# Prefetching the QKV phase's weights, biases and first x tiles during the setup phase, and moving the modulation arithmetic into the weight-quantisation loop

A Trainium2 kernel in raw Bass, reviewed for correctness before it was run.

## The reference

~~~python
import numpy as np
import jax
import jax.numpy as jnp
def _softmax(x, axis=-1):
    return jax.nn.softmax(x, axis=axis)
def _gelu(x):
    return jax.nn.gelu(x, approximate=True)
def _silu(x):
    return jax.nn.silu(x)
def _sigmoid(x):
    return jax.nn.sigmoid(x)
def _layernorm(x, axis=-1, eps=1e-05):
    m = jnp.mean(x, axis=axis, keepdims=True)
    v = jnp.var(x, axis=axis, keepdims=True)
    return (x - m) / jnp.sqrt(v + eps)
def _scatter_add(tgt, idx, src, axis=0):
    return tgt.at[idx].add(src)
def _segment_sum(src, seg, n):
    return jax.ops.segment_sum(src, seg, n)
kernel_name = 'mk_adaln_d1_jaxref_r4_285edd'
def setup_inputs(seed: int=0):
    np.random.seed(seed)
    _w = jnp.asarray
    def _L0_attn_setup():
        import jax, jax.numpy as jnp
        import numpy as np
        N_HEAD = 16
        key = jax.random.key(seed)
        k1, k2, k3, k4, k5 = jax.random.split(key, 5)
        B, T, C = (4, 512, 256)
        x = jax.random.normal(k1, (B, T, C), dtype=jnp.float32)
        w_attn = jax.random.normal(k2, (C, 3 * C), dtype=jnp.float32) * C ** (-0.5)
        b_attn = jax.random.normal(k3, (3 * C,), dtype=jnp.float32) * 0.02
        w_proj = jax.random.normal(k4, (C, C), dtype=jnp.float32) * C ** (-0.5)
        b_proj = jax.random.normal(k5, (C,), dtype=jnp.float32) * 0.02
        return {'x': x, 'w_attn': w_attn, 'b_attn': b_attn, 'w_proj': w_proj, 'b_proj': b_proj}
    _L0_attn_in = _L0_attn_setup()
    def _L0_ffn_setup():
        import jax, jax.numpy as jnp
        import numpy as np
        BLOCK = 16
        _GRID = jnp.array([0.0, 0.5, 1.0, 1.5, 2.0, 3.0, 4.0, 6.0], dtype=jnp.float32)
        _MID = jnp.array([0.25, 0.75, 1.25, 1.75, 2.5, 3.5, 5.0], dtype=jnp.float32)
        def fp4_quant_dequant(x):
            shape = x.shape
            xb = x.reshape(shape[:-1] + (shape[-1] // BLOCK, BLOCK))
            scale = jnp.max(jnp.abs(xb), axis=-1, keepdims=True) / 6.0
            scale = jnp.maximum(scale, jnp.float32(1e-12))
            xn = xb / scale
            idx = jnp.searchsorted(_MID, jnp.abs(xn))
            q = _GRID[idx] * jnp.sign(xn) * scale
            return q.reshape(shape)
        def fp4_linear(x, w):
            xq = fp4_quant_dequant(x)
            wq = fp4_quant_dequant(w)
            return jnp.einsum('bsk,nk->bsn', xq, wq)
        key = jax.random.key(seed)
        k1, k2, k3, k4 = jax.random.split(key, 4)
        H, I = (256, 704)
        x = jax.random.normal(k1, (4, 1024, H), dtype=jnp.float32)
        w_gate = jax.random.normal(k2, (I, H), dtype=jnp.float32) * 0.02
        w_up = jax.random.normal(k3, (I, H), dtype=jnp.float32) * 0.02
        w_down = jax.random.normal(k4, (H, I), dtype=jnp.float32) * 0.02
        return {'x': x, 'w_gate': w_gate, 'w_up': w_up, 'w_down': w_down}
    _L0_ffn_in = _L0_ffn_setup()
    _L0_c = _w((lambda *s: np.random.randn(*s).astype(np.float32) * 0.05)(2, 256))
    _L0_wmod = _w((lambda *s: np.random.randn(*s).astype(np.float32) * 0.05)(256, 6 * 256) * 256 ** (-0.5))
    _d = {'L0_attn_x': _L0_attn_in['x'], 'L0_attn_w_attn': _L0_attn_in['w_attn'], 'L0_attn_b_attn': _L0_attn_in['b_attn'], 'L0_attn_w_proj': _L0_attn_in['w_proj'], 'L0_attn_b_proj': _L0_attn_in['b_proj'], 'L0_ffn_w_gate': _L0_ffn_in['w_gate'], 'L0_ffn_w_up': _L0_ffn_in['w_up'], 'L0_ffn_w_down': _L0_ffn_in['w_down'], 'L0_c': _L0_c, 'L0_wmod': _L0_wmod}
    _x0 = _d['L0_attn_x']
    _d['L0_attn_x'] = jax.random.normal(jax.random.fold_in(jax.random.key(seed), 1), (2, 2048, 256), dtype=_x0.dtype)
    del _x0
    return _d
def reference(L0_attn_x, L0_attn_w_attn, L0_attn_b_attn, L0_attn_w_proj, L0_attn_b_proj, L0_ffn_w_gate, L0_ffn_w_up, L0_ffn_w_down, L0_c, L0_wmod):
    def _L0_attn_ref(x, w_attn, b_attn, w_proj, b_proj):
        import jax, jax.numpy as jnp
        import numpy as np
        N_HEAD = 16
        B, T, C = x.shape
        H = N_HEAD
        hd = C // H
        qkv = x @ w_attn + b_attn
        q, k, v = jnp.split(qkv, 3, axis=-1)
        q = q.reshape(B, T, H, hd).transpose(0, 2, 1, 3)
        k = k.reshape(B, T, H, hd).transpose(0, 2, 1, 3)
        v = v.reshape(B, T, H, hd).transpose(0, 2, 1, 3)
        att = jnp.einsum('bhqd,bhkd->bhqk', q, k) * hd ** (-0.5)
        causal = jnp.tril(jnp.ones((T, T), dtype=bool))
        att = jnp.where(causal[None, None], att, jnp.float32(-jnp.inf))
        att = jax.nn.softmax(att, axis=-1)
        y = jnp.einsum('bhqk,bhkd->bhqd', att, v)
        y = y.transpose(0, 2, 1, 3).reshape(B, T, C)
        return y @ w_proj + b_proj
    def _L0_ffn_ref(x, w_gate, w_up, w_down):
        import jax, jax.numpy as jnp
        import numpy as np
        BLOCK = 16
        _GRID = jnp.array([0.0, 0.5, 1.0, 1.5, 2.0, 3.0, 4.0, 6.0], dtype=jnp.float32)
        _MID = jnp.array([0.25, 0.75, 1.25, 1.75, 2.5, 3.5, 5.0], dtype=jnp.float32)
        def fp4_quant_dequant(x):
            shape = x.shape
            xb = x.reshape(shape[:-1] + (shape[-1] // BLOCK, BLOCK))
            scale = jnp.max(jnp.abs(xb), axis=-1, keepdims=True) / 6.0
            scale = jnp.maximum(scale, jnp.float32(1e-12))
            xn = xb / scale
            idx = jnp.searchsorted(_MID, jnp.abs(xn))
            q = _GRID[idx] * jnp.sign(xn) * scale
            return q.reshape(shape)
        def fp4_linear(x, w):
            xq = fp4_quant_dequant(x)
            wq = fp4_quant_dequant(w)
            return jnp.einsum('bsk,nk->bsn', xq, wq)
        gate = fp4_linear(x, w_gate)
        y = fp4_linear(x, w_up)
        h = jax.nn.silu(gate) * y
        return fp4_linear(h, w_down)
    x = L0_attn_x
    mod = (_silu(L0_c) @ L0_wmod).reshape(L0_c.shape[0], 6, 1, -1)
    sa, ca, ga, sb, cb, gb = (mod[:, 0], mod[:, 1], mod[:, 2], mod[:, 3], mod[:, 4], mod[:, 5])
    ga = (2 * (ga >= 0) - 1) * jnp.maximum(jnp.abs(ga), 0.25)
    gb = (2 * (gb >= 0) - 1) * jnp.maximum(jnp.abs(gb), 0.25)
    h = _layernorm(x, axis=-1) * (1 + ca) + sa
    x = x + ga * _L0_attn_ref(h, L0_attn_w_attn, L0_attn_b_attn, L0_attn_w_proj, L0_attn_b_proj)
    h = _layernorm(x, axis=-1) * (1 + cb) + sb
    x = x + gb * _L0_ffn_ref(h, L0_ffn_w_gate, L0_ffn_w_up, L0_ffn_w_down)
    return x
_drawn_inputs = setup_inputs
def setup_inputs(seed=0):
    import zlib
    import numpy as np
    out = dict(_drawn_inputs(seed))
    spreads = {}
    factors = {'L0_attn_b_attn': 8.0,
     'L0_attn_b_proj': 8.0,
     'L0_ffn_w_gate': 7.74,
     'L0_ffn_w_up': 7.386,
     'L0_ffn_w_down': 7.325}
    for name, (base, spread) in spreads.items():
        noise = np.random.default_rng([zlib.crc32(name.encode()), seed]).standard_normal(out[name].shape)
        drawn = base * np.exp(spread * noise) if base else spread * noise
        out[name] = jnp.asarray(drawn.astype(out[name].dtype))
    for name, factor in factors.items():
        out[name] = (out[name] * factor).astype(out[name].dtype)
    return out
~~~

## The kernel before

This version passed the check below.

Parts that the change does not touch are left out, as marked.

~~~python
from contextlib import ExitStack
import concourse.bass as bass
from concourse import mybir
F32 = mybir.dt.float32
BF16 = mybir.dt.bfloat16
U32 = mybir.dt.uint32
ALU = mybir.AluOpType
ACT = mybir.ActivationFunctionType
AX = mybir.AxisListType
P = 128
B, T, C = 2, 2048, 256
H = 16
HD = C // H
I = 704
QB = 16
NT = T // P
GT = 512
NG = T // GT
CT = C // P
QUAD = 4
NQUAD = B * H // QUAD
QC = QUAD * HD
EPS = 1e-5
NEG = -3.0e38
IW = [P] * (I // P) + [I % P]
WR = 88
WA = I // WR
TERMS = [(0, 0), (0, 1), (1, 0), (1, 1), (0, 2), (2, 0)]
KR = HD * len(TERMS)
KRM = KR + 3
BUFS = 3
DOWN = 2.0 ** -22
TIES_DOWN = DOWN * (1.0 - 2.0 ** -21)
BELOW = 1.0 - 2.0 ** -16
def need(eng, sem, value):
    if isinstance(value, int) and value < 1:
        return
    eng.wait_ge(sem, value)
def wait_apart(eng, sem, value, passed):
    if isinstance(value, int):
        return need(eng, sem, value)
    eng.wait_ge(sem, value)
    eng.sem_inc(passed, 1)
class Chain:
    def __init__(self, eng, sem, base=0):
        self.eng, self.sem, self.base, self.n = eng, sem, base, 0
    def __call__(self, ins, passed=None):
        ins.then_inc(self.sem, 1)
        self.n += 1
        if passed is not None:
            wait_apart(self.eng, self.sem, self.base + self.n, passed)
        else:
            self.eng.wait_ge(self.sem, self.base + self.n)
def block_kernel(nc, x, w_attn, b_attn, w_proj, b_proj, w_gate, w_up, w_down, c, wmod, out):
    qs_dram = nc.dram_tensor("q_parts", [3, B * C, T], BF16, kind="Internal").ap()
    ks_dram = nc.dram_tensor("k_parts", [3, B * C, T], BF16, kind="Internal").ap()
    v_dram = nc.dram_tensor("v_quads", [NQUAD, T, QC], F32, kind="Internal").ap()
    y_dram = nc.dram_tensor("y_quads", [NQUAD, T, QC], F32, kind="Internal").ap()
    neg_dram = nc.dram_tensor("neg_rows_dram", [NG, 3, QUAD, GT // P, P], BF16, kind="Internal").ap()
    with ExitStack() as keep:
        def sb(name, shape, dt=F32):
            return keep.enter_context(nc.sbuf_tensor(name, shape, dt))
        kept = dict(
            identf=sb("identf", [P, P]), identb=sb("identb", [P, P], BF16),
            mask_q=sb("mask_q", [P, P], BF16),
            mod=sb("mod", [P, B, 6, C]),
            wproj=sb("wproj", [P, CT, C]), bproj=sb("bproj", [P, C]),
            wgT=sb("wgT", [P, CT, I]), wuT=sb("wuT", [P, CT, I]), wdT=sb("wdT", [P, len(IW), C]),
            nhalf=sb("nhalf", [P, 4]),
            qk_in=[keep.enter_context(nc.semaphore(f"qk_in{j}")) for j in range(2)],
            banks=keep.enter_context(nc.psum_tensor("banks", [P, 8, 512], F32)),
        )
        setup_phase(nc, kept, w_proj, b_proj, w_gate, w_up, w_down, c, wmod)
        with ExitStack() as ring:
            kept["q_in"] = ring.enter_context(nc.sbuf_tensor("q_in", [KRM, BUFS * QUAD, T], BF16))
            kept["k_in"] = ring.enter_context(nc.sbuf_tensor("k_in", [KRM, BUFS * QUAD, T], BF16))
            qkv_phase(nc, kept, x, w_attn, b_attn, qs_dram, ks_dram, v_dram)
            attention_phase(nc, kept, qs_dram, ks_dram, v_dram, y_dram, neg_dram)
        ffn_phase(nc, kept, x, y_dram, out)
def quant_scale(dve, chain, src, tiles, nb):
    chain(dve.tensor_reduce(tiles["am"][:, 0:nb], src.rearrange("p (a b) -> p a b", b=QB), AX.X, ALU.max,
                            apply_absolute_value=True))
    chain(dve.tensor_scalar(tiles["am"][:, 0:nb], tiles["am"][:, 0:nb], 1.0 / 6.0, 1e-12, ALU.mult, ALU.max))
    chain(dve.tensor_scalar(tiles["back"][:, 0:nb], tiles["am"][:, 0:nb], -1.0 / DOWN, None, ALU.mult))
    return dve.reciprocal(tiles["inv"][:, 0:nb], tiles["am"][:, 0:nb])
def quant_normalise(pool, src, tiles, nb):
    return pool.tensor_tensor(tiles["xn"][:, 0:nb * QB].rearrange("p (a b) -> p a b", b=QB),
                              src.rearrange("p (a b) -> p a b", b=QB),
                              tiles["inv"][:, 0:nb].unsqueeze(2).to_broadcast([src.shape[0], nb, QB]), ALU.mult)
def quant_magic(act, tiles, n):
    act.activation(tiles["big"][:, 0:n], tiles["xn"][:, 0:n], ACT.Abs, scale=BELOW)
    return act.activation(tiles["xk"][:, 0:n], tiles["xn"][:, 0:n], ACT.Copy, scale=TIES_DOWN)
def quant_round(dve, chain, tiles, n):
    big, xk = tiles["big"][:, 0:n], tiles["xk"][:, 0:n]
    chain(dve.scalar_tensor_tensor(out=xk, in0=big, scalar=1.5, in1=xk, op0=ALU.max, op1=ALU.add))
    return dve.scalar_tensor_tensor(out=xk, in0=big, scalar=1.5, in1=xk, op0=ALU.max, op1=ALU.subtract)
def quant_back(pool, dst, tiles, nb):
    return pool.tensor_tensor(dst.rearrange("p (a b) -> p a b", b=QB),
                              tiles["xk"][:, 0:nb * QB].rearrange("p (a b) -> p a b", b=QB),
                              tiles["back"][:, 0:nb].unsqueeze(2).to_broadcast([dst.shape[0], nb, QB]), ALU.mult)
class Rows:
    def __init__(self, tiles, rows):
        self.tiles, self.rows = tiles, rows
    def __getitem__(self, name):
        return self.tiles[name][0:self.rows, :]
def setup_phase(nc, kept, w_proj, b_proj, w_gate, w_up, w_down, c, wmod):
    banks, identf, mod = kept["banks"], kept["identf"], kept["mod"]
    with ExitStack() as ctx:
        def sb(name, shape, dt=F32):
            return ctx.enter_context(nc.sbuf_tensor(name, shape, dt))
        def sem(name):
            return ctx.enter_context(nc.semaphore(name))
        passed = sem("passed")
        wg, wu = sb("wg", [WR, WA, C]), sb("wu", [WR, WA, C])
        wd = sb("wd", [P, CT, I])
        wm = sb("wm", [P, CT, 6 * C])
        cc, ec, sc = sb("cc", [P, CT, B]), sb("ec", [P, CT, B]), sb("sc", [P, CT, B])
        brow, ones = sb("brow", [1, C]), sb("ones", [1, P])
        flip = sb("flip", [P, B, C])
        scratch = [{k: sb(f"{k}{i}", [P, n]) for k, n in
                    (("am", 64), ("inv", 64), ("back", 64), ("xn", 1024), ("big", 1024), ("xk", 1024))}
# ... lines 122 to 127 left out
        for w, wT, first in ((wg, kept["wgT"], 0), (wu, kept["wuT"], 2)):
            for a in range(2):
                for k in range(CT):
                    src = [(w[:, half * a + j, k * P:(k + 1) * P], j * WR, WR) for j in range(half)]
                    moves.append((first + a, P, src, half * WR, wT[:, k, half * WR * a:half * WR * (a + 1)]))
        for m in range(CT):
            full = len(IW) - 1
            src = [(wd[:, m, k * P:(k + 1) * P], k * P, P) for k in range(4)]
            moves.append((4 + m, P, src, 512, kept["wdT"][:, 0:4, m * P:(m + 1) * P]))
            moves.append((4 + m, P, [(wd[:, m, 4 * P:5 * P], 0, P)], P, kept["wdT"][:, 4, m * P:(m + 1) * P]))
            moves.append((4 + m, IW[full], [(wd[:, m, full * P:I], 0, P)], P,
                          kept["wdT"][0:IW[full], full, m * P:(m + 1) * P]))
        loaded_mod, loaded_w, loaded_misc = sem("loaded_mod"), sem("loaded_w"), sem("loaded_misc")
        zeroed, idents, consts = sem("zeroed"), sem("idents"), sem("consts")
        c_exp, c_silu = sem("c_exp"), sem("c_silu")
        mod_mm, mod_copied, bias_mm = sem("mod_mm"), sem("mod_copied"), sem("bias_mm")
        dve_own, pool_own = sem("dve_own"), sem("pool_own")
        scaled, normed, magic, rounded, quantised = (sem(n) for n in
                                                     ("scaled", "normed", "magic", "rounded", "quantised"))
        wt_mm, wt_copied = sem("wt_mm"), sem("wt_copied")
        block = ctx.enter_context(nc.Block())
        @block.sync
        def _(sp):
            sp.dma_start(wm[:], wmod.rearrange("(t p) n -> p t n", p=P)).then_inc(loaded_mod, 16)
            sp.dma_start(wg[:], w_gate.rearrange("(a p) c -> p a c", p=WR)).then_inc(loaded_w, 16)
            sp.dma_start(wu[:], w_up.rearrange("(a p) c -> p a c", p=WR)).then_inc(loaded_w, 16)
            sp.dma_start(wd[:], w_down.rearrange("(m p) i -> p m i", p=P)).then_inc(loaded_w, 16)
            sp.dma_start(kept["wproj"][:], w_proj.rearrange("(t p) n -> p t n", p=P)).then_inc(loaded_misc, 16)
            sp.dma_start(brow[:], b_proj.rearrange("(a n) -> a n", a=1)).then_inc(loaded_misc, 16)
            sp.wait_ge(loaded_misc, 32)
        @block.gpsimd
        def _(pool):
            for t, v in ((identf, 0.0), (kept["identb"], 0.0), (kept["mask_q"], 0.0)):
                pool.memset(t[:], v).then_inc(zeroed, 1)
            pool.memset(kept["nhalf"][:], -0.5).then_inc(consts, 1)
            pool.memset(ones[:], 1.0).then_inc(consts, 1)
            pool.wait_ge(zeroed, 3)
            for t in (identf, kept["identb"]):
                pool.affine_select(out=t[:], in_=t[:], compare_op=ALU.not_equal, fill=1.0, base=0,
                                   pattern=[[-1, P]], channel_multiplier=1).then_inc(idents, 1)
            pool.affine_select(out=kept["mask_q"][:], in_=kept["mask_q"][:], compare_op=ALU.is_ge, fill=NEG, base=0,
                               pattern=[[-1, P]], channel_multiplier=1).then_inc(idents, 1)
            n = len(pieces)
            for i in range(n + 2):
                if i < n:
                    rows, src = pieces[i]
                    pool.wait_ge(scaled, i + 1)
                    need(pool, magic, i - 2)
                    quant_normalise(pool, src, Rows(scratch[i % 3], rows), src.shape[1] // QB).then_inc(normed, 1)
                if i >= 2:
                    rows, src = pieces[i - 2]
                    pool.wait_ge(rounded, i - 1)
                    quant_back(pool, src, Rows(scratch[(i - 2) % 3], rows), src.shape[1] // QB)\
                        .then_inc(quantised, 1)
        @block.scalar
        def _(act):
            act.dma_start(cc[:, 0, :], c[:, 0:P].rearrange("b p -> p b"), allow_slow_non_contiguous=True)\
               .then_inc(loaded_mod, 16)
            act.dma_start(cc[:, 1, :], c[:, P:C].rearrange("b p -> p b"), allow_slow_non_contiguous=True)\
               .then_inc(loaded_mod, 16)
            act.wait_ge(loaded_mod, 48)
            act.activation(ec[:], cc[:], ACT.Exp, scale=-1.0).then_inc(c_exp, 1)
            for i, (rows, src) in enumerate(pieces):
                act.wait_ge(normed, i + 1)
                need(act, rounded, i - 2)
                need(act, quantised, i - 2)
                quant_magic(act, Rows(scratch[i % 3], rows), src.shape[1]).then_inc(magic, 1)
                if i < 2:
                    for k in range(3):
                        act.wait_ge(mod_mm, 3 * i + k + 1)
                        act.activation(mod[:, i, 2 * k:2 * k + 2, :].rearrange("p a c -> p (a c)"),
                                       banks[:, k, :], ACT.Copy).then_inc(mod_copied, 1)
            for i, (_, rows, _, width, dst) in enumerate(moves):
                act.wait_ge(wt_mm, i + 1)
                src = banks[0:rows, 4 + i % 4, 0:width]
                if dst.ndim == 3:
                    src = src.rearrange("p (k n) -> p k n", n=P)
                act.activation(dst, src, ACT.Copy).then_inc(wt_copied, 1)
        @block.vector
        def _(dve):
            chain = Chain(dve, dve_own)
            dve.wait_ge(c_exp, 1)
            chain(dve.tensor_scalar(ec[:], ec[:], 1.0, None, ALU.add))
            chain(dve.reciprocal(ec[:], ec[:]))
            dve.tensor_tensor(sc[:], cc[:], ec[:], ALU.mult).then_inc(c_silu, 1)
            dve.wait_ge(loaded_w, 48)
            n = len(pieces)
            for i in range(n + 1):
                if i < n:
                    rows, src = pieces[i]
                    need(dve, quantised, i - 2)
                    quant_scale(dve, chain, src, Rows(scratch[i % 3], rows), src.shape[1] // QB)\
                        .then_inc(scaled, 1)
                if i >= 1:
                    rows, src = pieces[i - 1]
                    dve.wait_ge(magic, i)
                    quant_round(dve, chain, Rows(scratch[(i - 1) % 3], rows), src.shape[1]).then_inc(rounded, 1)
            dve.wait_ge(mod_copied, 6)
            for k in (1, 4):
                dve.tensor_scalar(mod[:, :, k, :], mod[:, :, k, :], 1.0, None, ALU.add)
            for k in (2, 5):
                chain(dve.tensor_scalar(flip[:], mod[:, :, k, :], 0.0, 2.0, ALU.is_ge, ALU.mult))
                chain(dve.scalar_tensor_tensor(out=mod[:, :, k, :], in0=mod[:, :, k, :], scalar=-1.0,
                                               in1=mod[:, :, k, :], op0=ALU.mult, op1=ALU.max))
                chain(dve.tensor_scalar(mod[:, :, k, :], mod[:, :, k, :], 0.25, None, ALU.max))
                chain(dve.scalar_tensor_tensor(out=mod[:, :, k, :], in0=flip[:], scalar=1.0, in1=mod[:, :, k, :],
                                               op0=ALU.subtract, op1=ALU.mult))
            dve.wait_ge(bias_mm, 1)
            chain(dve.tensor_copy(kept["bproj"][:], banks[:, 3, 0:C]))
        @block.tensor
        def _(pe):
            pe.wait_ge(c_silu, 1)
            pe.wait_ge(loaded_mod, 48)
            for b in range(B):
                for k in range(3):
                    need(pe, mod_copied, 3 * b - 2 + k)
                    for t in range(CT):
                        mm = pe.matmul(banks[:, k, :], sc[:, t, b:b + 1].to_broadcast([P, P]),
                                       wm[:, t, k * 512:(k + 1) * 512], start=(t == 0), stop=(t == CT - 1))
                    mm.then_inc(mod_mm, 1)
            pe.wait_ge(loaded_misc, 32)
            pe.wait_ge(consts, 2)
            pe.matmul(banks[:, 3, 0:C], ones[:], brow[:], start=True, stop=True).then_inc(bias_mm, 1)
            pe.wait_ge(idents, 3)
            for i, (piece, rows, sources, _, _) in enumerate(moves):
                pe.wait_ge(quantised, piece + 1)
                need(pe, wt_copied, i - 3)
                for src, at, w in sources:
                    t = pe.transpose(banks[0:rows, 4 + i % 4, at:at + w], src, identf[0:w, 0:w])
                t.then_inc(wt_mm, 1)
def qkv_phase(nc, kept, x, w_attn, b_attn, qs_dram, ks_dram, v_dram):
    banks, identf, mod = kept["banks"], kept["identf"], kept["mod"]
    TG = GT // P
    M = 2 * CT
    ORDER = [("first", 0), ("first", 1), ("rest", 0), ("first", 2), ("rest", 1), ("first", 3), ("rest", 2), ("rest", 3)]
    with ExitStack() as ctx:
        def sb(name, shape, dt=F32):
            return ctx.enter_context(nc.sbuf_tensor(name, shape, dt))
        def sem(name):
            return ctx.enter_context(nc.semaphore(name))
        passed = sem("passed")
        wa = sb("wa", [P, CT, 3 * C])
        bqk, brow, ones, bv = sb("bqk", [P, M]), sb("bvrow", [1, C]), sb("ones1", [1, P]), sb("bv", [P, C])
        xg = sb("xg", [P, B, TG, C])
        hn = sb("hn", [P, TG, C])
        stats, mv, rstd = sb("stats", [P, TG, 6]), sb("mv", [P, B, TG, 2]), sb("rstd", [P, B, TG])
        hT = sb("hT", [P, B, CT, GT])
        full = sb("full", [P, M, GT])
        rest = sb("rest", [P, M, GT])
        parts = sb("parts", [P, B, M, 3, GT], BF16)
        vs = sb("vs", [P, B, TG, C])
        w_in, consts, bias_mm, bias_ok = sem("w_in"), sem("consts1"), sem("bias_mm1"), sem("bias_ok")
        x_in = [sem(f"x_in{b}") for b in range(B)]
        dve_own, pool_own = sem("dve_own1"), sem("pool_own1")
        moments, rstd_ok, h_ok, hT_mm, hT_ok = (sem(n) for n in ("moments", "rstd_ok", "h_ok", "hT_mm", "hT_ok"))
        qk_mm, first_ok, rest_ok, second_ok, third_ok = (sem(n) for n in
                                                         ("qk_mm", "first_ok", "rest_ok", "second_ok", "third_ok"))
        v_mm, v_ok = sem("v_mm"), sem("v_ok")
        parts_out = [sem(f"parts_out{b}") for b in range(B)]
        v_out = [sem(f"v_out{b}") for b in range(B)]
        block = ctx.enter_context(nc.Block())
        def load(eng, i, b):
            src = x[b, bass.ds(i * GT, GT), :].rearrange("(t p) c -> p t c", p=P)
            eng.dma_start(xg[:, b, :, :], src).then_inc(x_in[b], 16)
        def units(eng, unit):
            for n in range(B):
                unit(n, 0, n)
            with eng.Fori(1, NG - 1) as i:
                for b in range(B):
                    unit(2 * i + b, i, b)
            for b in range(B):
                unit(2 * (NG - 1) + b, NG - 1, b)
        @block.sync
        def _(sp):
            for b in range(B):
                load(sp, 0, b)
            sp.dma_start(wa[:], w_attn.rearrange("(t p) n -> p t n", p=P)).then_inc(w_in, 16)
            sp.dma_start(brow[:], b_attn[2 * C:3 * C].rearrange("(a n) -> a n", a=1)).then_inc(w_in, 16)
            sp.dma_start(bqk[:], b_attn[0:2 * C].rearrange("(m p) -> p m", p=P),
                         allow_slow_non_contiguous=True).then_inc(w_in, 16)
            def unit(n, i, b):
                if isinstance(n, int) and n == B * NG - 1:
                    sp.wait_ge(parts_out[0], 16 * M * NG)
                    load_quad(sp, kept, qs_dram, ks_dram, 0, 0, which=(0,))
                for m in range(M):
                    sp.wait_ge(third_ok, M * n + m + 1)
                    dram = qs_dram if m < CT else ks_dram
                    row = b * C + (m % CT) * P
                    sp.dma_start(dram[:, row:row + P, bass.ds(i * GT, GT)].rearrange("t p n -> p t n"),
                                 parts[:, b, m, :, :]).then_inc(parts_out[b], 16)
                sp.wait_ge(v_ok, 2 * n + 2)
                for t in range(TG):
                    sp.dma_start(v_dram[b * NG:(b + 1) * NG, bass.ds(i * GT + t * P, P), :].rearrange("g p d -> p g d"),
                                 vs[:, b, t, :].rearrange("p (g d) -> p g d", d=QC)).then_inc(v_out[b], 16)
            units(sp, unit)
            load_quad(sp, kept, qs_dram, ks_dram, 0, 0, which=(1,))
            for b in range(B):
                sp.wait_ge(parts_out[b], 16 * M * NG)
                sp.wait_ge(v_out[b], 16 * TG * NG)
        @block.gpsimd
        def _(pool):
            pool.memset(ones[:], 1.0).then_inc(consts, 1)
            def unit(n, i, b):
                wait_apart(pool, moments, n + 1, passed)
                pool.tensor_scalar(rstd[:, b, :], mv[:, b, :, 1], EPS, None, ALU.add).then_inc(pool_own, 1)
                pool.wait_ge(pool_own, n + 1)
                pool.tensor_tensor(rstd[:, b, :], rstd[:, b, :], kept["nhalf"][:], ALU.pow).then_inc(rstd_ok, 1)
            units(pool, unit)
        @block.vector
        def _(dve):
            dve.wait_ge(bias_mm, 1)
            dve.tensor_copy(bv[:], banks[:, 0, 0:C]).then_inc(bias_ok, 1)
            OWN = 3
            def take_moments(n, i, b):
                chain = Chain(dve, dve_own, OWN * n)
                dve.wait_ge(x_in[b], 16 * (i + 1))
                for t in range(TG):
                    ins = dve.bn_stats(stats[:, t, :], xg[:, b, t, :])
                chain(ins, passed=passed)
                for t in range(TG):
                    ins = dve.bn_aggr(mv[:, b, t, :], stats[:, t, :])
                ins.then_inc(moments, 1)
            def normalise(n, b):
                chain = Chain(dve, dve_own, OWN * n + 1)
                dve.wait_ge(rstd_ok, n + 1)
                need(dve, hT_mm, n)
                for t in range(TG):
                    ins = dve.tensor_scalar(hn[:, t, :], xg[:, b, t, :], mv[:, b, t, 0:1], rstd[:, b, t:t + 1],
                                            ALU.subtract, ALU.mult)
                chain(ins)
                bc = [mod[:, b, k, :].unsqueeze(1).to_broadcast([P, TG, C]) for k in (1, 0)]
                chain(dve.tensor_tensor(hn[:], hn[:], bc[0], ALU.mult))
                dve.tensor_tensor(hn[:], hn[:], bc[1], ALU.add).then_inc(h_ok, 1)
            def unit(n, i, b):
                if not isinstance(n, int) or n < B * NG - 1:
# ... lines 363 to 365 left out
                for what, m in ORDER:
                    if what == "first":
                        dve.wait_ge(first_ok, M * n + m + 1)
                        if m == 0:
                            need(dve, third_ok, M * n)
                        dve.tensor_tensor(rest[:, m, :], full[:, m, :], parts[:, b, m, 0, :], ALU.subtract)\
                           .then_inc(rest_ok, 1)
                    else:
                        dve.wait_ge(second_ok, M * n + m + 1)
                        dve.tensor_tensor(parts[:, b, m, 2, :], rest[:, m, :], parts[:, b, m, 1, :],
                                          ALU.subtract).then_inc(third_ok, 1)
                need(dve, v_out[b], 16 * TG * i)
                for j in range(2):
                    dve.wait_ge(v_mm, 2 * n + j + 1)
                    dve.tensor_tensor(vs[:, b, 2 * j:2 * j + 2, :], banks[:, 6 + j, :].rearrange("p (t c) -> p t c", c=C),
                                      bv[:].unsqueeze(1).to_broadcast([P, 2, C]), ALU.add).then_inc(v_ok, 1)
            take_moments(0, 0, 0)
            normalise(0, 0)
            take_moments(1, 0, 1)
            units(dve, unit)
        @block.scalar
        def _(act):
            act.wait_ge(w_in, 48)
            act.mul(bqk[:, 0:CT], bqk[:, 0:CT], HD ** -0.5).then_inc(bias_ok, 1)
            act.wait_ge(bias_ok, 2)
            def turn_h(n, b):
                act.wait_ge(hT_mm, n + 1)
                need(act, v_mm, 2 * n - 2)
                act.activation(hT[:, b, :, :], banks[:, 0:2, :], ACT.Copy).then_inc(hT_ok, 1)
            def unit(n, i, b):
                if not isinstance(n, int) or n < B * NG - 2:
                    act.wait_ge(h_ok, n + 1)
                    load(act, i + 1, b)
                for what, m in ORDER:
                    if what == "first":
                        act.wait_ge(qk_mm, M * n + m + 1)
                        if m == 0:
                            need(act, rest_ok, M * n)
                            need(act, parts_out[b], 16 * M * i)
                        s = HD ** -0.5 if m < CT else 1.0
                        act.activation(full[:, m, :], banks[:, 2 + m, :], ACT.Identity, bias=bqk[:, m:m + 1], scale=s)
                        act.activation(parts[:, b, m, 0, :], banks[:, 2 + m, :], ACT.Identity,
                                       bias=bqk[:, m:m + 1], scale=s).then_inc(first_ok, 1)
                    else:
                        act.wait_ge(rest_ok, M * n + m + 1)
                        act.activation(parts[:, b, m, 1, :], rest[:, m, :], ACT.Copy).then_inc(second_ok, 1)
                    if (what, m) == ("first", 2) and (not isinstance(n, int) or n < B * NG - 1):
                        turn_h(n + 1, 1 - b)
# ... lines 414 to 416 left out
        def _(pe):
            pe.wait_ge(w_in, 48)
            pe.wait_ge(consts, 1)
            pe.matmul(banks[:, 0, 0:C], ones[:], brow[:], start=True, stop=True).then_inc(bias_mm, 1)
            pe.wait_ge(bias_ok, 2)
            def turn_h(n):
                pe.wait_ge(h_ok, n + 1)
                need(pe, hT_ok, n)
                for t in range(TG):
                    for k in range(CT):
                        tr = pe.transpose(banks[:, k, t * P:(t + 1) * P], hn[:, t, k * P:(k + 1) * P], identf[:])
                tr.then_inc(hT_mm, 1)
            def unit(n, i, b):
                pe.wait_ge(hT_ok, n + 1)
                for m in range(M):
# ... lines 432 to 434 left out
                    for k in range(CT):
                        mm = pe.matmul(banks[:, 2 + m, :], wa[:, k, m * P:(m + 1) * P], hT[:, b, k, :],
                                       start=(k == 0), stop=(k == CT - 1))
                    mm.then_inc(qk_mm, 1)
# ... lines 439 to 447 left out
            units(pe, unit)
def load_quad(sp, kept, qs_dram, ks_dram, G, place, which=(0, 1)):
    for j in which:
        lo, hi = [(0, GT), (GT, T)][j]
# ... lines 452 to 456 left out
STEPS = [(qb, kt) for qb in range(NG) for kt in range((qb + 1) * GT // P)]
UNITS = []
# ... lines 459 to 464 left out
NS, NU, NP = len(STEPS), len(UNITS), 2 * len(STEPS)
MAX_FROM, MAX_TO = 1, 39
SLOTS = 4
# ... lines 468 to 495 left out
OWN_MAX = 4
EVENTS = NU + 2 * NG
# ... lines 498 to 505 left out
def attention_phase(nc, kept, qs_dram, ks_dram, v_dram, y_dram, neg_dram):
    banks, identf, identb = kept["banks"], kept["identf"], kept["identb"]
    with ExitStack() as ctx:
        def sb(name, shape, dt=F32):
            return ctx.enter_context(nc.sbuf_tensor(name, shape, dt))
        def sem(name):
            return ctx.enter_context(nc.semaphore(name))
# ... lines 513 to 525 left out
        RING = {False: [4, 5, 7], True: [4, 5, 7, 0, 1, 2, 3]}
# ... lines 527 to 538 left out
        def load_v(sp, G):
            need(sp, v_ok, G)
            sp.dma_start(v_stage[:].rearrange("p t h d -> p t (h d)"),
                         v_dram[bass.ds(G, 1), :, :].rearrange("g (t p) c -> p (g t) c", p=P)).then_inc(v_here, 16)
        def ring(G, kind):
            banks_of, n = RING[kind == "maxima"], 0
# ... lines 545 to 640 left out
        def finish_y(dve, chain, G, qb, event_no, bank):
# ... lines 642 to 646 left out
            dve.tensor_tensor(ys[:, qb % 2, :, :, :], o[:, :, :, 0:HD],
                              rsum[:].unsqueeze(3).to_broadcast([P, 4, QUAD, HD]), ALU.mult).then_inc(ring_read, 1)
        def vector_part(dve, G, buf, kind):
            chain = Chain(dve, dve_own, links(G))
            for _, _, (what, i), n, bank in ring(G, kind):
                if what == "unit":
# ... lines 653 to 657 left out
                    if i + 1 == NU or UNITS[i + 1][0] != qb:
# ... lines 659 to 664 left out
                        chain(dve.tensor_copy(neg3[:, 1, :], rem[:]))
                        dve.tensor_tensor(neg3[:, 2, :], rem[:], neg3[:, 1, :], ALU.subtract).then_inc(neg_ok, 1)
                elif what == "max":
                    dve.wait_ge(neg_turned, NG * (G + 1) + i + 1)
# ... lines 669 to 681 left out
        def scalar_part(act, G, kind):
            for s, (qb, kt) in enumerate(STEPS):
# ... lines 684 to 690 left out
                if s and kt == 0:
                    take_o(act, G, qb - 1)
        def quads(eng, body):
            body(0, 0, "first")
            with eng.Fori(0, (NQUAD - 2) // BUFS) as i:
# ... lines 696 to 698 left out
        LAST = NQUAD - 1
# ... lines 700 to 712 left out
        def _(pool):
            for i in range(BUFS):
                pool.memset(v_in[i][:, :, :, HD:2 * HD], 1.0).then_inc(consts, 1)
            pool.wait_ge(consts, BUFS)
            pool.memset(k_in[KR:KRM, :, :], 1.0).then_inc(consts, 1)
            pool.wait_ge(consts, BUFS + 1)
            def spread(G, buf):
                need(pool, pv_mm, NS * (G - 1))
# ... lines 721 to 745 left out
        def _(pe):
            tensor_part(pe, -1, BUFS - 1, "maxima")
            pe.wait_ge(consts, BUFS + 1)
            pe.wait_ge(ring_read, events_before(0))
            quads(pe, lambda G, buf, kind: tensor_part(pe, G, buf, kind))
# ... lines 751 to 753 left out
def ffn_phase(nc, kept, x, y_dram, out):
    banks, identf, mod = kept["banks"], kept["identf"], kept["mod"]
    NTILE = B * NT
    STAGES = 8
    FIRST = 10
    NB1, NB2 = C // QB, I // QB
    HI = I // 2
    with ExitStack() as ctx:
        def sb(name, shape, dt=F32):
            return ctx.enter_context(nc.sbuf_tensor(name, shape, dt))
        def sem(name):
            return ctx.enter_context(nc.semaphore(name))
# ... lines 766 to 789 left out
        block = ctx.enter_context(nc.Block())
        def run(eng, step):
            for s in range(FIRST):
                step(s, s % 2)
# ... lines 794 to 804 left out
        def _(sp):
            def load(n, b, j):
                sp.dma_start(xt[:, b, :], x[b, bass.ds(j * P, P), :]).then_inc(xy_in[b], 16)
                sp.dma_start(yt[:, b, :].rearrange("p (g d) -> p g d", d=QC),
                             y_dram[b * NG:(b + 1) * NG, bass.ds(j * P, P), :].rearrange("g p d -> p g d"))\
                  .then_inc(xy_in[b], 16)
            def step(s, par, j):
# ... lines 812 to 814 left out
                if (t := tile(s, par, 7)):
                    n, b = t
                    sp.wait_ge(out_ok, n + 1)
                    jo = j - 4 if par == 0 else j - 3
                    sp.dma_start(out[b, bass.ds(jo * P, P), :], ot[:, b, :]).then_inc(out_done[b], 16)
            for s in range(FIRST):
                step(s, s % 2, s // 2)
# ... lines 822 to 829 left out
        def _(pool):
            def step(s, par):
# ... lines 832 to 836 left out
                if (t := tile(s, par, 1)):
                    n, b = t
                    need(pool, hn_ok, n - 1)
                    wait_apart(pool, moments, n + 1, passed)
                    pool.tensor_scalar(rstd[:, b:b + 1], mv[:, b, 1:2], EPS, None, ALU.add).then_inc(pool_own, 1)
                    pool.wait_ge(pool_own, 2 * n + 1)
                    pool.tensor_tensor(rstd[:, b:b + 1], rstd[:, b:b + 1], kept["nhalf"][:, 0:1], ALU.pow)\
# ... lines 844 to 849 left out
                if (t := tile(s, par, 1)):
                    n, b = t
                    pool.wait_ge(hn_ok, n + 1)
                    pool.tensor_tensor(hn[:, b, :], hn[:, b, :], mod[:, b, 4, :], ALU.mult).then_inc(pool_own, 1)
                    pool.wait_ge(pool_own, 2 * n + 2)
                    pool.tensor_tensor(hn[:, b, :], hn[:, b, :], mod[:, b, 3, :], ALU.add).then_inc(mod_ok, 1)
                if (t := tile(s, par, 2)):
                    n, b = t
# ... lines 858 to 865 left out
        def _(dve):
            OWN = {7: 1, 5: 1, 4: 3, 2: 4, 1: 3}
# ... lines 868 to 871 left out
            def step(s, par):
# ... lines 873 to 878 left out
                if (t := tile(s, par, 7)):
# ... lines 880 to 883 left out
                    dve.tensor_tensor(ot[:, b, :], ot[:, b, :], x2[:, bass.ds(n, 1), :].rearrange("p a c -> p (a c)"),
                                      ALU.add).then_inc(out_ok, 1)
                if (t := tile(s, par, 1)):
                    n, b = t
# ... lines 888 to 891 left out
                    chain(dve.tensor_tensor(x2n, x2n, mod[:, b, 2, :], ALU.mult))
                    dve.tensor_tensor(x2n, x2n, xt[:, b, :], ALU.add).then_inc(x2_ok, 1)
                    need(dve, hn_ok, n - 1)
                    wait_apart(dve, x2_ok, n + 1, passed)
                    chain(dve.bn_stats(stats[:, b, :], x2n), passed=passed)
                    dve.bn_aggr(mv[:, b, :], stats[:, b, :]).then_inc(moments, 1)
                if (t := tile(s, par, 4)):
# ... lines 899 to 902 left out
                    dve.tensor_tensor(act_in[:, b, :].rearrange("p (a n) -> p a n", a=2),
                                      gate[:, b, :].rearrange("p (a n) -> p a n", a=2),
                                      banks[:, 4:6, 0:HI], ALU.mult).then_inc(h_ok, 1)
                    dve.wait_ge(h_ok, n + 1)
                    need(dve, q2["quantised"], n - 1)
                    quant_scale(dve, chain, act_in[:, b, :], tiles2[b], NB2).then_inc(q2["scaled"], 1)
                if (t := tile(s, par, 1)):
# ... lines 910 to 912 left out
                    dve.tensor_scalar(hn[:, b, :], x2[:, bass.ds(n, 1), :].rearrange("p a c -> p (a c)"),
                                      mv[:, b, 0:1], rstd[:, b:b + 1],
                                      ALU.subtract, ALU.mult).then_inc(hn_ok, 1)
                if (t := tile(s, par, 2)):
                    n, b = t
# ... lines 918 to 1017 left out
_INS = ['L0_attn_x', 'L0_attn_w_attn', 'L0_attn_b_attn', 'L0_attn_w_proj', 'L0_attn_b_proj', 'L0_ffn_w_gate',
        'L0_ffn_w_up', 'L0_ffn_w_down', 'L0_c', 'L0_wmod']
_OUTS = [((B, T, C), 'float32')]
def kernel(**inputs):
# ... lines 1022 to 1027 left out
    for name in _INS:
        a = _np.ascontiguousarray(inputs[name])
        arrays[f"in_{name}"] = a
        args.append(nc.dram_tensor(f"in_{name}", a.shape, _mybir.dt.from_np(a.dtype), kind="ExternalInput").ap())
    for i, (shape, dtype) in enumerate(_OUTS):
        dt = _mybir.dt.from_np(_np.dtype(dtype))
        args.append(nc.dram_tensor(f"out_{i}", shape, dt, kind="ExternalOutput").ap())
# ... lines 1035 to 1038 left out
~~~

## The change

The QKV phase used to start by loading its own weights, biases and first two groups of `x`, so its engines idled on DMA. This version moves those tensors and their semaphores into `kept` and issues the loads at the tail of the setup phase's sync queue, so that they land while the weights are still being quantised and transposed. It also moves the vector engine's work on `mod` (adding one, and the sign-and-floor for the gates) from after the quantisation loop to its trip 3, where the modulation values should already be present.

~~~diff
--- before.py
+++ after.py
@@ -66,16 +66,20 @@
             mod=sb("mod", [P, B, 6, C]),
             wproj=sb("wproj", [P, CT, C]), bproj=sb("bproj", [P, C]),
             wgT=sb("wgT", [P, CT, I]), wuT=sb("wuT", [P, CT, I]), wdT=sb("wdT", [P, len(IW), C]),
             nhalf=sb("nhalf", [P, 4]),
+            wa=sb("wa", [P, CT, 3 * C]), bqk=sb("bqk", [P, 2 * CT]), bv_row=sb("bv_row", [1, C]),
+            xg=sb("xg", [P, B, GT // P, C]),
+            w_in=keep.enter_context(nc.semaphore("w_in")),
+            x_in=[keep.enter_context(nc.semaphore(f"x_in{b}")) for b in range(B)],
             qk_in=[keep.enter_context(nc.semaphore(f"qk_in{j}")) for j in range(2)],
             banks=keep.enter_context(nc.psum_tensor("banks", [P, 8, 512], F32)),
         )
-        setup_phase(nc, kept, w_proj, b_proj, w_gate, w_up, w_down, c, wmod)
+        setup_phase(nc, kept, x, w_attn, b_attn, w_proj, b_proj, w_gate, w_up, w_down, c, wmod)
         with ExitStack() as ring:
             kept["q_in"] = ring.enter_context(nc.sbuf_tensor("q_in", [KRM, BUFS * QUAD, T], BF16))
             kept["k_in"] = ring.enter_context(nc.sbuf_tensor("k_in", [KRM, BUFS * QUAD, T], BF16))
-            qkv_phase(nc, kept, x, w_attn, b_attn, qs_dram, ks_dram, v_dram)
+            qkv_phase(nc, kept, x, qs_dram, ks_dram, v_dram)
             attention_phase(nc, kept, qs_dram, ks_dram, v_dram, y_dram, neg_dram)
         ffn_phase(nc, kept, x, y_dram, out)
 def quant_scale(dve, chain, src, tiles, nb):
     chain(dve.tensor_reduce(tiles["am"][:, 0:nb], src.rearrange("p (a b) -> p a b", b=QB), AX.X, ALU.max,
@@ -102,9 +106,12 @@
     def __init__(self, tiles, rows):
         self.tiles, self.rows = tiles, rows
     def __getitem__(self, name):
         return self.tiles[name][0:self.rows, :]
-def setup_phase(nc, kept, w_proj, b_proj, w_gate, w_up, w_down, c, wmod):
+def load_x(eng, kept, x, i, b):
+    eng.dma_start(kept["xg"][:, b, :, :], x[b, bass.ds(i * GT, GT), :].rearrange("(t p) c -> p t c", p=P))\
+       .then_inc(kept["x_in"][b], 16)
+def setup_phase(nc, kept, x, w_attn, b_attn, w_proj, b_proj, w_gate, w_up, w_down, c, wmod):
     banks, identf, mod = kept["banks"], kept["identf"], kept["mod"]
     with ExitStack() as ctx:
         def sb(name, shape, dt=F32):
             return ctx.enter_context(nc.sbuf_tensor(name, shape, dt))
@@ -153,8 +160,15 @@
             sp.dma_start(wu[:], w_up.rearrange("(a p) c -> p a c", p=WR)).then_inc(loaded_w, 16)
             sp.dma_start(wd[:], w_down.rearrange("(m p) i -> p m i", p=P)).then_inc(loaded_w, 16)
             sp.dma_start(kept["wproj"][:], w_proj.rearrange("(t p) n -> p t n", p=P)).then_inc(loaded_misc, 16)
             sp.dma_start(brow[:], b_proj.rearrange("(a n) -> a n", a=1)).then_inc(loaded_misc, 16)
+            for b in range(B):
+                load_x(sp, kept, x, 0, b)
+            w_in = kept["w_in"]
+            sp.dma_start(kept["wa"][:], w_attn.rearrange("(t p) n -> p t n", p=P)).then_inc(w_in, 16)
+            sp.dma_start(kept["bv_row"][:], b_attn[2 * C:3 * C].rearrange("(a n) -> a n", a=1)).then_inc(w_in, 16)
+            sp.dma_start(kept["bqk"][:], b_attn[0:2 * C].rearrange("(m p) -> p m", p=P),
+                         allow_slow_non_contiguous=True).then_inc(w_in, 16)
             sp.wait_ge(loaded_misc, 32)
         @block.gpsimd
         def _(pool):
             for t, v in ((identf, 0.0), (kept["identb"], 0.0), (kept["mask_q"], 0.0)):
@@ -221,18 +235,19 @@
                 if i >= 1:
                     rows, src = pieces[i - 1]
                     dve.wait_ge(magic, i)
                     quant_round(dve, chain, Rows(scratch[(i - 1) % 3], rows), src.shape[1]).then_inc(rounded, 1)
-            dve.wait_ge(mod_copied, 6)
-            for k in (1, 4):
-                dve.tensor_scalar(mod[:, :, k, :], mod[:, :, k, :], 1.0, None, ALU.add)
-            for k in (2, 5):
-                chain(dve.tensor_scalar(flip[:], mod[:, :, k, :], 0.0, 2.0, ALU.is_ge, ALU.mult))
-                chain(dve.scalar_tensor_tensor(out=mod[:, :, k, :], in0=mod[:, :, k, :], scalar=-1.0,
-                                               in1=mod[:, :, k, :], op0=ALU.mult, op1=ALU.max))
-                chain(dve.tensor_scalar(mod[:, :, k, :], mod[:, :, k, :], 0.25, None, ALU.max))
-                chain(dve.scalar_tensor_tensor(out=mod[:, :, k, :], in0=flip[:], scalar=1.0, in1=mod[:, :, k, :],
-                                               op0=ALU.subtract, op1=ALU.mult))
+                if i == 3:
+                    dve.wait_ge(mod_copied, 6)
+                    for k in (1, 4):
+                        dve.tensor_scalar(mod[:, :, k, :], mod[:, :, k, :], 1.0, None, ALU.add)
+                    for k in (2, 5):
+                        chain(dve.tensor_scalar(flip[:], mod[:, :, k, :], 0.0, 2.0, ALU.is_ge, ALU.mult))
+                        chain(dve.scalar_tensor_tensor(out=mod[:, :, k, :], in0=mod[:, :, k, :], scalar=-1.0,
+                                                       in1=mod[:, :, k, :], op0=ALU.mult, op1=ALU.max))
+                        chain(dve.tensor_scalar(mod[:, :, k, :], mod[:, :, k, :], 0.25, None, ALU.max))
+                        chain(dve.scalar_tensor_tensor(out=mod[:, :, k, :], in0=flip[:], scalar=1.0, in1=mod[:, :, k, :],
+                                                       op0=ALU.subtract, op1=ALU.mult))
             dve.wait_ge(bias_mm, 1)
             chain(dve.tensor_copy(kept["bproj"][:], banks[:, 3, 0:C]))
         @block.tensor
         def _(pe):
@@ -254,9 +269,9 @@
                 need(pe, wt_copied, i - 3)
                 for src, at, w in sources:
                     t = pe.transpose(banks[0:rows, 4 + i % 4, at:at + w], src, identf[0:w, 0:w])
                 t.then_inc(wt_mm, 1)
-def qkv_phase(nc, kept, x, w_attn, b_attn, qs_dram, ks_dram, v_dram):
+def qkv_phase(nc, kept, x, qs_dram, ks_dram, v_dram):
     banks, identf, mod = kept["banks"], kept["identf"], kept["mod"]
     TG = GT // P
     M = 2 * CT
     ORDER = [("first", 0), ("first", 1), ("rest", 0), ("first", 2), ("rest", 1), ("first", 3), ("rest", 2), ("rest", 3)]
@@ -265,31 +280,26 @@
             return ctx.enter_context(nc.sbuf_tensor(name, shape, dt))
         def sem(name):
             return ctx.enter_context(nc.semaphore(name))
         passed = sem("passed")
-        wa = sb("wa", [P, CT, 3 * C])
-        bqk, brow, ones, bv = sb("bqk", [P, M]), sb("bvrow", [1, C]), sb("ones1", [1, P]), sb("bv", [P, C])
-        xg = sb("xg", [P, B, TG, C])
+        wa, bqk, brow, xg, w_in, x_in = (kept[k] for k in ("wa", "bqk", "bv_row", "xg", "w_in", "x_in"))
+        ones, bv = sb("ones1", [1, P]), sb("bv", [P, C])
         hn = sb("hn", [P, TG, C])
         stats, mv, rstd = sb("stats", [P, TG, 6]), sb("mv", [P, B, TG, 2]), sb("rstd", [P, B, TG])
         hT = sb("hT", [P, B, CT, GT])
         full = sb("full", [P, M, GT])
         rest = sb("rest", [P, M, GT])
         parts = sb("parts", [P, B, M, 3, GT], BF16)
         vs = sb("vs", [P, B, TG, C])
-        w_in, consts, bias_mm, bias_ok = sem("w_in"), sem("consts1"), sem("bias_mm1"), sem("bias_ok")
-        x_in = [sem(f"x_in{b}") for b in range(B)]
+        consts, bias_mm, bias_ok = sem("consts1"), sem("bias_mm1"), sem("bias_ok")
         dve_own, pool_own = sem("dve_own1"), sem("pool_own1")
         moments, rstd_ok, h_ok, hT_mm, hT_ok = (sem(n) for n in ("moments", "rstd_ok", "h_ok", "hT_mm", "hT_ok"))
         qk_mm, first_ok, rest_ok, second_ok, third_ok = (sem(n) for n in
                                                          ("qk_mm", "first_ok", "rest_ok", "second_ok", "third_ok"))
         v_mm, v_ok = sem("v_mm"), sem("v_ok")
         parts_out = [sem(f"parts_out{b}") for b in range(B)]
         v_out = [sem(f"v_out{b}") for b in range(B)]
         block = ctx.enter_context(nc.Block())
-        def load(eng, i, b):
-            src = x[b, bass.ds(i * GT, GT), :].rearrange("(t p) c -> p t c", p=P)
-            eng.dma_start(xg[:, b, :, :], src).then_inc(x_in[b], 16)
         def units(eng, unit):
             for n in range(B):
                 unit(n, 0, n)
             with eng.Fori(1, NG - 1) as i:
@@ -298,14 +308,8 @@
             for b in range(B):
                 unit(2 * (NG - 1) + b, NG - 1, b)
         @block.sync
         def _(sp):
-            for b in range(B):
-                load(sp, 0, b)
-            sp.dma_start(wa[:], w_attn.rearrange("(t p) n -> p t n", p=P)).then_inc(w_in, 16)
-            sp.dma_start(brow[:], b_attn[2 * C:3 * C].rearrange("(a n) -> a n", a=1)).then_inc(w_in, 16)
-            sp.dma_start(bqk[:], b_attn[0:2 * C].rearrange("(m p) -> p m", p=P),
-                         allow_slow_non_contiguous=True).then_inc(w_in, 16)
             def unit(n, i, b):
                 if isinstance(n, int) and n == B * NG - 1:
                     sp.wait_ge(parts_out[0], 16 * M * NG)
                     load_quad(sp, kept, qs_dram, ks_dram, 0, 0, which=(0,))
@@ -394,9 +398,9 @@
                 act.activation(hT[:, b, :, :], banks[:, 0:2, :], ACT.Copy).then_inc(hT_ok, 1)
             def unit(n, i, b):
                 if not isinstance(n, int) or n < B * NG - 2:
                     act.wait_ge(h_ok, n + 1)
-                    load(act, i + 1, b)
+                    load_x(act, kept, x, i + 1, b)
                 for what, m in ORDER:
                     if what == "first":
                         act.wait_ge(qk_mm, M * n + m + 1)
                         if m == 0:
~~~

## The check

The check is the build for the chip, then a run in the instruction-level simulator with its race detector on. The run must end, and the outputs must be finite and agree with the reference within bounds. The ways it can end:

A. it passes
B. a data race: two accesses to the same memory (SBUF, PSUM or DRAM) that nothing orders, a PSUM bank conflict among them
C. a semaphore race: a wait that different increments can meet, or an increment or clear that is not ordered with a wait and can change what the wait sees
D. deadlock or hang: instructions wait on each other for ever, whether the build finds the cycle, the simulator stops, or the run times out
E. NaN or inf turns up in an output or on the way
F. wrong values: finite, but they differ from the reference by more than the check allows
G. a read of memory that was never written or still holds another tile's data, or an access out of bounds
H. the build refuses the kernel: no space, an operand or instruction that the hardware rules do not allow, or a check of the builder such as low-precision accumulation
I. the chip stops the program with an error

## The review, before the run

**SBUF space (least trust).** `wa` (6144 B per partition), `bqk` (16), `bv_row` (1024) and `xg` (8192) now live for the whole kernel: 15376 B.
- The other `kept` tensors sum to about 33808 B. `q_in` and `k_in` take 12·2048·2 = 49152 B each, 98304 B together.
- QKV phase: its total does not change, since the same tensors were allocated inside it before. It comes to about 210.7 kB against roughly 213 kB (208 KiB) usable on trn2, so it still fits.
- Setup: 49 kB kept, 39 kB scratch and about 50 kB of weights and small tiles. Safe.
- FFN: the ring is gone by then, so there is ample room.
- Attention: 33808 + 15376 + 98304 leaves about 65.5 kB for its own tensors, whose allocations are left out. With bf16 probabilities and `v_in`, about 40 kB is likely. With fp32 for both and four full-quad slots it would be near the edge. This cannot be closed from the visible lines.

**DMAs in flight across the block boundary.** Setup's sync engine does not wait for `x_in` or `w_in` before its block ends.
- The destinations are `kept` tensors, so neither the ring nor any QKV tensor can take their addresses.
- The semaphores are `kept` too, so they are neither released nor reused between phases.
- `qk_in` already works this way: `load_quad(..., which=(1,))` is issued at the end of the QKV sync program and is not waited for there.

**Counts on the moved semaphores.**
- `w_in`: three DMAs of 16 make 48. PE and ACT both run `wait_ge(w_in, 48)` before touching `wa`, `brow` or `bqk`. No partial count is waited on.
- `x_in[b]`: setup gives 16 for group 0, and `load_x(act, kept, x, i + 1, b)` gives 16 more per trip. `take_moments` waits for `16 * (i + 1)`.
- The second load is issued only after `act.wait_ge(h_ok, n + 1)`. That follows the normalise which consumed the previous group, so two loads of one `b` are never in flight together and `xg[:, b]` is not overwritten early. This ordering is unchanged.
- Loads are issued for groups 0 to 3 of each `b`, and all are waited for.

**Modulation at `i == 3`.**
- `moves` names pieces 0 to 5, so `n` is 6, the loop runs `i` = 0..6 and the block executes exactly once.
- At that trip DVE has already passed `dve.wait_ge(magic, 3)`. ACT raises that third count at its own trip 2, after it copied both batches of `mod` at trips 0 and 1. So `wait_ge(mod_copied, 6)` adds no new dependency.
- The chain behind it is `c_silu` from DVE before the loop, then the PE matmuls with `need(pe, mod_copied, 3 * b - 2 + k)`, then the ACT copies. None of them needs DVE beyond the early quantisation trips, so there is no cycle.
- In the quantisation loop Pool waits on `scaled`, `magic` and `rounded` only. It sees a delay and nothing more.

**Same-engine hazards on DVE.**
- Each gate step goes through `chain`, which increments `dve_own` and waits for its running count. The Python counter follows emission order, so moving the block keeps counts and waits in step. Nobody else waits on `dve_own`.
- `flip` is rewritten for `k = 5` only after the chained read for `k = 2`.
- The two unchained adds on `k` = 1 and 4 touch disjoint slices, and later phases read them after the block ends, as before. The quantisation scratch is disjoint from `mod` and `flip`.

**PSUM.** The modulation uses banks 0 to 2, the bias bank 3, the transposes banks 4 to 7. DVE still reads bank 3 only after `bias_mm`. Unchanged.

**Shapes and signatures.** `xg` is `[P, B, GT // P, C]`, equal to the old `TG` form, and `bqk` is `[P, 2 * CT]`, equal to `M`. Both changed functions match their call sites. The visible caller of the removed `load` is replaced. `bv_row` avoids setup's own `brow`.

**Numerics.** The operations and operands are identical; only their time of issue differs. No read loses its wait.

Chances: A 83%, B 3%, C 3%, D 2%, E 0.5%, F 1%, G 1%, H 6%, I 0.5%.
Forecast: A.

## The result

The version passed the check.

## Which parts matter

Each of these was run through the same check:

- the change without its part at lines 157 to 234 (from `sp.wait_ge(loaded_misc, 32)`) of the kernel before: deadlocked ("DeadlockException: Deadlock detected! / simulate(): machine quiescent with 22 timeline(s) still parked — deadlock: /   core 0 I-1168: parked on SemWait { wait: SyncWait { sync_type: semaphore, id: 100, ant_name: Some("w_in"), wait_mode: sem_ge_imm, wait_value: Some(48), wait_reg: None }, receive_overhead_ns: 12 }")
- the change without its part at lines 279 to 291 (from `w_in, consts, bias_mm, bias_ok = sem("w_in"), sem("consts1"), sem("bia`) of the kernel before: was refused by the build ("AssertionError: semaphore name "w_in" already allocated /   line 1043, in kernel: block_kernel(nc, *args) /   line 81, in block_kernel: qkv_phase(nc, kept, x, qs_dram, ks_dram, v_dram)")

## Why

**Prefetch and its semaphores.** The five loads now stand in setup's sync program, before `sp.wait_ge(loaded_misc, 32)`. No setup engine waits for them. Their waiters come later in code order, in the QKV phase: ACT and PE each run `wait_ge(w_in, 48)`, and `take_moments` runs `dve.wait_ge(x_in[b], 16 * (i + 1))`. Three DMAs of 16 make exactly 48, and one load per `b` makes the first 16. The waits work across the phase boundary because the semaphores and the destinations both live in `kept`.

The first run with a part left out confirms that these loads are the only source for the first wait. Without that part, nothing increments `w_in`, and the simulator reports a `SemWait` on `w_in` with `wait_value: Some(48)`. That part also contains the `mod` move, so the run says nothing about the move alone.

**One allocation per semaphore name.** `w_in` and `x_in` are now held for the whole kernel, so the QKV phase must take them from `kept`. With its own `sem("w_in")` left in, the build stops with `semaphore name "w_in" already allocated`. Names such as `passed` are created again in the QKV phase, but setup's copy has been released by then.

**Reuse of `xg`.** The next group is loaded by `load_x(act, kept, x, i + 1, b)` after `act.wait_ge(h_ok, n + 1)`. The four `tensor_scalar` instructions of `normalise`, one per `t`, are the last readers of the old group. The fourth is chained before the operation that raises `h_ok`, so the new load cannot overwrite data still being read. Setup neither reads nor writes `xg` apart from the prefetch.

**The `mod` move.** Up to the `if i == 3` block, DVE's trip 3 has posted `scaled` four times and passed `dve.wait_ge(magic, 3)`. ACT posts its third `magic` in its trip 2, after issuing the copies of its trips 0 and 1, three each. `dve.wait_ge(mod_copied, 6)` then waits for those six copies and adds no new dependency. Those copies therefore need nothing further from DVE, so the wait closes no cycle.

One slip nearby would have failed (not run):
- At `i == 0`, DVE would wait for six copies before posting its second `scaled`. Pool's second normalise waits for that `scaled`, and ACT's trip 1 waits for that normalise before its last three copies. That is a cycle.

The gate steps remain in `chain`, whose count follows emission order, so moving them keeps increments and waits in step.

**Space.** The moved tensors take 6144 + 16 + 1024 + 8192 = 15376 bytes per partition. The QKV total is the same as before. Setup, attention and the FFN each have that much less room. Setup has plenty left. In attention, 65504 of about 212992 bytes remain after `kept` and the ring. The tensors of attention and of the FFN are in lines left out, so their sums cannot be finished here; the passing build shows that they fit.

**Not settled.** No run isolates the `mod` move, and no timing is shown, so whether the prefetch or the move saves time is open. The size of `pieces` is inferred from the piece numbers in `moves`.

## On a chip

The full counts carry over: by the Trainium skill's page "DMA: Bandwidth & Descriptors", three DMAs sharing `w_in` are safe to wait on only at their full sum, and the code waits for 48. The same page says that DMAs from all issuing engines share the same 16 DMA engines, so whether the prefetch delays setup's own loads needs a timed run; nothing shown measures it.

## The review in hindsight

The forecast was right. The step that decided it was matching each moved increment to its wait ("three DMAs of 16 make 48") together with noting that destinations and semaphores both outlive setup. The run that deadlocked on `w_in` and the refused duplicate name bear out those two points. The count for trip 3, from `magic` 3 back to the six copies, was also worked with real numbers.

One figure was loose: setup's "about 50 kB of weights and small tiles" adds up to about 38 kB from the visible `sb` lines (8192 + 8192 + 5632 + 12288, plus about 3.6 kB of small tiles). The error was on the cautious side and changed nothing. Ranking attention's space as least trusted was fair, since its allocations are left out.

## What to carry to other kernels

When a load moves into an earlier phase, move its destination and its semaphore to a scope that covers both phases, remove the old allocation, and check that the increments still add up to the wait: the runs show a refused name when the old allocation stays and a deadlock when the loads are missing. When several DMAs in flight together share a semaphore, wait for their full sum: by the skill's DMA page, a smaller count can be met before one of them has landed.
